# Extra filler pieces in the TensorE schedule of the layer 0 attention, in the first batch and the last

A Trainium2 kernel in raw Bass, reviewed for correctness before it was run.

## The reference

~~~python
import numpy as np
import jax
import jax.numpy as jnp
def _softmax(x, axis=-1):
    return jax.nn.softmax(x, axis=axis)
def _gelu(x):
    return jax.nn.gelu(x, approximate=True)
def _silu(x):
    return jax.nn.silu(x)
def _sigmoid(x):
    return jax.nn.sigmoid(x)
def _layernorm(x, axis=-1, eps=1e-05):
    m = jnp.mean(x, axis=axis, keepdims=True)
    v = jnp.var(x, axis=axis, keepdims=True)
    return (x - m) / jnp.sqrt(v + eps)
def _scatter_add(tgt, idx, src, axis=0):
    return tgt.at[idx].add(src)
def _segment_sum(src, seg, n):
    return jax.ops.segment_sum(src, seg, n)
kernel_name = 'mk_xattn_ffn_d2_seqx_r4_8c0225'
def setup_inputs(seed: int=0):
    np.random.seed(seed)
    _w = jnp.asarray
    def _rec_inputs():
        import jax
        import jax.numpy as jnp
        _rk = jax.random.key(seed)
        x = 7.22e-05 + 1 * jax.random.normal(jax.random.fold_in(_rk, 1), (8, 256, 512), jnp.float32)
        _lenS = 256 - jax.random.randint(jax.random.fold_in(_rk, 7), (8,), 0, max(1, 256 // 4) + 1, jnp.int32)
        _lenS2 = 256 - jax.random.randint(jax.random.fold_in(_rk, 8), (8,), 0, max(1, 256 // 4) + 1, jnp.int32)
        _ctx_512P = jax.random.normal(jax.random.fold_in(_rk, 11), (8, 16, 128), jnp.float32)
        _ctx_512c = jax.random.dirichlet(jax.random.fold_in(_rk, 511), 0.3 * jnp.ones((16,), jnp.float32), (8, 256))
        _ctx_512t = jnp.einsum('bsk,bkd->bsd', _ctx_512c, _ctx_512P)
        _ctx_512t = _ctx_512t * jax.lax.rsqrt(jnp.mean(jnp.square(_ctx_512t)) + 1e-12) * 0.953939
        ctx_512 = -0.000514642 + 1.00011 * (_ctx_512t + 0.3 * jax.random.normal(jax.random.fold_in(_rk, 611), (8, 256, 128), jnp.float32))
        return (x, ctx_512)
    x, ctx_512 = _rec_inputs()
    def _L0_xattn_setup():
        import jax, jax.numpy as jnp
        import numpy as np
        B, S, H, NH, L = (2, 512, 512, 16, 128)
        HD = H // NH
        key = jax.random.key(seed)
        k1, k2, k3, k4, k5 = jax.random.split(key, 5)
        scale = 0.02
        return {'q': jax.random.normal(k1, (B, S, H), dtype=jnp.float32), 'latent_kv': jax.random.normal(k2, (B, S, L), dtype=jnp.float32), 'Wq': jax.random.normal(k3, (H, H), dtype=jnp.float32) * scale, 'Wkv_expand': jax.random.normal(k4, (2 * H, L), dtype=jnp.float32) * scale, 'Wout': jax.random.normal(k5, (H, H), dtype=jnp.float32) * scale}
    _L0_xattn_all = _L0_xattn_setup()
    _L0_xattn_in = {k: v for k, v in _L0_xattn_all.items() if k in ('Wq', 'Wkv_expand', 'Wout')}
    del _L0_xattn_all
    def _L0_ffn_setup():
        import jax, jax.numpy as jnp
        import numpy as np
        D_MODEL = 512
        D_FF = 2048
        def _act_quant(x):
            scale = 127.0 / jnp.clip(jnp.max(jnp.abs(x), axis=-1, keepdims=True), 1e-05)
            xq = jnp.clip(jnp.round(x * scale), -128.0, 127.0) / scale
            return x + jax.lax.stop_gradient(xq - x)
        def _weight_quant(w):
            scale = 1.0 / jnp.clip(jnp.mean(jnp.abs(w)), 1e-05)
            wq = jnp.clip(jnp.round(w * scale), -1.0, 1.0) / scale
            return w + jax.lax.stop_gradient(wq - w)
        def _bitlinear(x, w):
            return jnp.einsum('bsd,fd->bsf', _act_quant(x), _weight_quant(w))
        key = jax.random.key(seed)
        k_x, k_w1, k_w2 = jax.random.split(key, 3)
        x = jax.random.normal(k_x, (4, 1024, D_MODEL), dtype=jnp.float32)
        W1 = jax.random.normal(k_w1, (D_FF, D_MODEL), dtype=jnp.float32) / np.sqrt(D_MODEL)
        W2 = jax.random.normal(k_w2, (D_MODEL, D_FF), dtype=jnp.float32) / np.sqrt(D_FF)
        return {'x': x, 'W1': W1, 'W2': W2}
    _L0_ffn_all = _L0_ffn_setup()
    _L0_ffn_in = {k: v for k, v in _L0_ffn_all.items() if k in ('W1', 'W2')}
    del _L0_ffn_all
    def _L1_xattn_setup():
        import jax, jax.numpy as jnp
        import numpy as np
        B, S, L = (2, 256, 256)
        DIM_Q, H, K, D_C, D_CQ, R = (512, 16, 128, 128, 384, 64)
        def _rope_tables(seq_len, dim, dtype):
            inv_freq = 1.0 / 10000.0 ** (jnp.arange(0, dim, 2, dtype=dtype) / dim)
            t = jnp.arange(seq_len, dtype=dtype)
            freqs = t[:, None] * inv_freq[None, :]
            sin = jnp.repeat(jnp.sin(freqs), 2, axis=-1)
            cos = jnp.repeat(jnp.cos(freqs), 2, axis=-1)
            return (sin, cos)
        def _rotate_half(x):
            h = x.shape[-1] // 2
            return jnp.concatenate([-x[..., h:], x[..., :h]], axis=-1)
        key = jax.random.key(seed)
        ks = jax.random.split(key, 8)
        s_in = 1.0 / np.sqrt(DIM_Q)
        s_k = 1.0 / np.sqrt(K)
        s_cq = 1.0 / np.sqrt(D_CQ)
        s_c = 1.0 / np.sqrt(D_C)
        return {'hidden_q': jax.random.normal(ks[0], (B, S, DIM_Q), jnp.float32), 'kv_c': jax.random.normal(ks[1], (B, L, D_C), jnp.float32), 'Wq': jax.random.normal(ks[2], (H * K, DIM_Q), jnp.float32) * s_in, 'w_kc_q': jax.random.normal(ks[3], (H, K, D_CQ), jnp.float32) * s_k, 'w_kc_kv': jax.random.normal(ks[4], (H, K, D_C), jnp.float32) * s_k, 'W_qr': jax.random.normal(ks[5], (H, D_CQ, R), jnp.float32) * s_cq / np.sqrt(R), 'W_kr': jax.random.normal(ks[6], (H, D_C, R), jnp.float32) * s_c, 'Wo': jax.random.normal(ks[7], (DIM_Q, H * K), jnp.float32) * s_k}
    _L1_xattn_all = _L1_xattn_setup()
    _L1_xattn_in = {k: v for k, v in _L1_xattn_all.items() if k in ('Wq', 'w_kc_q', 'w_kc_kv', 'W_qr', 'W_kr', 'Wo')}
    del _L1_xattn_all
    def _L1_ffn_setup():
        import jax, jax.numpy as jnp
        import numpy as np
        H = 512
        E = 8
        K = 2
        I = 16
        key = jax.random.key(seed)
        k1, k2, k3, k4 = jax.random.split(key, 4)
        B, T = (2, 1024)
        x = jax.random.normal(k1, (B, T, H), dtype=jnp.float32)
        router_w = jax.random.normal(k2, (E, H), dtype=jnp.float32) / np.sqrt(H)
        down_w = jax.random.normal(k3, (E, I, H), dtype=jnp.float32) / np.sqrt(H)
        up_w = jax.random.normal(k4, (E, H, I), dtype=jnp.float32) / np.sqrt(I)
        return {'x': x, 'router_w': router_w, 'down_w': down_w, 'up_w': up_w}
    _L1_ffn_all = _L1_ffn_setup()
    _L1_ffn_in = {k: v for k, v in _L1_ffn_all.items() if k in ('router_w', 'down_w', 'up_w')}
    del _L1_ffn_all
    return {'x': x, 'ctx_512': ctx_512, 'L0_xattn_Wq': _L0_xattn_in['Wq'], 'L0_xattn_Wkv_expand': _L0_xattn_in['Wkv_expand'], 'L0_xattn_Wout': _L0_xattn_in['Wout'], 'L0_ffn_W1': _L0_ffn_in['W1'], 'L0_ffn_W2': _L0_ffn_in['W2'], 'L1_xattn_Wq': _L1_xattn_in['Wq'], 'L1_xattn_w_kc_q': _L1_xattn_in['w_kc_q'], 'L1_xattn_w_kc_kv': _L1_xattn_in['w_kc_kv'], 'L1_xattn_W_qr': _L1_xattn_in['W_qr'], 'L1_xattn_W_kr': _L1_xattn_in['W_kr'], 'L1_xattn_Wo': _L1_xattn_in['Wo'], 'L1_ffn_router_w': _L1_ffn_in['router_w'], 'L1_ffn_down_w': _L1_ffn_in['down_w'], 'L1_ffn_up_w': _L1_ffn_in['up_w']}
def reference(x, ctx_512, L0_xattn_Wq, L0_xattn_Wkv_expand, L0_xattn_Wout, L0_ffn_W1, L0_ffn_W2, L1_xattn_Wq, L1_xattn_w_kc_q, L1_xattn_w_kc_kv, L1_xattn_W_qr, L1_xattn_W_kr, L1_xattn_Wo, L1_ffn_router_w, L1_ffn_down_w, L1_ffn_up_w):
    import jax
    import jax.numpy as jnp
    def _L0_xattn_ref(q, latent_kv, Wq, Wkv_expand, Wout):
        import jax, jax.numpy as jnp
        import numpy as np
        B, S, H, NH, L = (2, 512, 512, 16, 128)
        HD = H // NH
        b, sq, _ = q.shape
        sk = latent_kv.shape[1]
        qp = q @ Wq.T
        kv = latent_kv @ Wkv_expand.T
        k, v = jnp.split(kv, 2, axis=-1)
        qh = qp.reshape(b, sq, NH, HD).transpose(0, 2, 1, 3)
        kh = k.reshape(b, sk, NH, HD).transpose(0, 2, 1, 3)
        vh = v.reshape(b, sk, NH, HD).transpose(0, 2, 1, 3)
        inv_sqrt_d = 1.0 / jnp.sqrt(jnp.float32(HD))
        scores = jnp.einsum('bhqd,bhkd->bhqk', qh, kh) * inv_sqrt_d
        causal = jnp.tril(jnp.ones((sq, sk), dtype=bool))
        scores = jnp.where(causal, scores, jnp.finfo(scores.dtype).min)
        attn = jax.nn.softmax(scores, axis=-1)
        out = jnp.einsum('bhqk,bhkd->bhqd', attn, vh)
        out = out.transpose(0, 2, 1, 3).reshape(b, sq, H)
        return out @ Wout.T
    def _L0_ffn_ref(x, W1, W2):
        import jax, jax.numpy as jnp
        import numpy as np
        D_MODEL = 512
        D_FF = 2048
        def _act_quant(x):
            scale = 127.0 / jnp.clip(jnp.max(jnp.abs(x), axis=-1, keepdims=True), 1e-05)
            xq = jnp.clip(jnp.round(x * scale), -128.0, 127.0) / scale
            return x + jax.lax.stop_gradient(xq - x)
        def _weight_quant(w):
            scale = 1.0 / jnp.clip(jnp.mean(jnp.abs(w)), 1e-05)
            wq = jnp.clip(jnp.round(w * scale), -1.0, 1.0) / scale
            return w + jax.lax.stop_gradient(wq - w)
        def _bitlinear(x, w):
            return jnp.einsum('bsd,fd->bsf', _act_quant(x), _weight_quant(w))
        h = jax.nn.silu(_bitlinear(x, W1))
        return _bitlinear(h, W2)
    def _L1_xattn_ref(hidden_q, kv_c, Wq, w_kc_q, w_kc_kv, W_qr, W_kr, Wo):
        import jax, jax.numpy as jnp
        import numpy as np
        B, S, L = (2, 256, 256)
        DIM_Q, H, K, D_C, D_CQ, R = (512, 16, 128, 128, 384, 64)
        def _rope_tables(seq_len, dim, dtype):
            inv_freq = 1.0 / 10000.0 ** (jnp.arange(0, dim, 2, dtype=dtype) / dim)
            t = jnp.arange(seq_len, dtype=dtype)
            freqs = t[:, None] * inv_freq[None, :]
            sin = jnp.repeat(jnp.sin(freqs), 2, axis=-1)
            cos = jnp.repeat(jnp.cos(freqs), 2, axis=-1)
            return (sin, cos)
        def _rotate_half(x):
            h = x.shape[-1] // 2
            return jnp.concatenate([-x[..., h:], x[..., :h]], axis=-1)
        b, s, _ = hidden_q.shape
        l = kv_c.shape[1]
        q_hk = (hidden_q @ Wq.T).reshape(b, s, H, K)
        q_big = jnp.einsum('bshk,hkq->bshq', q_hk, w_kc_q)
        sin, cos = _rope_tables(l, D_C, kv_c.dtype)
        kv_rope = kv_c * cos[None] + _rotate_half(kv_c) * sin[None]
        q_r = jnp.einsum('bshq,hqr->bhsr', q_big, W_qr)
        k_r = jnp.einsum('bld,hdr->bhlr', kv_rope, W_kr)
        scores = jnp.einsum('bhsr,bhlr->bhsl', q_r, k_r)
        attn = jax.nn.softmax(scores, axis=-1)
        ctx_c = jnp.einsum('bhsl,bld->bhsd', attn, kv_rope)
        ctx_lat = jnp.einsum('bhsd,hkd->bshk', ctx_c, w_kc_kv)
        out = ctx_lat.reshape(b, s, H * K) @ Wo.T
        return out
    def _L1_ffn_ref(x, router_w, down_w, up_w):
        import jax, jax.numpy as jnp
        import numpy as np
        H = 512
        E = 8
        K = 2
        I = 16
        logits = jnp.einsum('bth,eh->bte', x, router_w)
        weights = jax.nn.softmax(logits, axis=-1)
        top_w, top_idx = jax.lax.top_k(weights, K)
        topk_mask = jnp.sum(jax.nn.one_hot(top_idx, E, dtype=x.dtype), axis=-2)
        gate = weights * topk_mask
        h = jnp.einsum('bth,eih->beti', x, down_w)
        a = jax.nn.silu(h)
        expert_out = jnp.einsum('beti,ehi->beth', a, up_w)
        out = jnp.einsum('beth,bte->bth', expert_out, gate)
        return out
    x = x + _L0_xattn_ref(_layernorm(x, axis=-1), ctx_512, L0_xattn_Wq, L0_xattn_Wkv_expand, L0_xattn_Wout)
    x = x + _L0_ffn_ref(_layernorm(x, axis=-1), L0_ffn_W1, L0_ffn_W2)
    x = x + _L1_xattn_ref(_layernorm(x, axis=-1), ctx_512, L1_xattn_Wq, L1_xattn_w_kc_q, L1_xattn_w_kc_kv, L1_xattn_W_qr, L1_xattn_W_kr, L1_xattn_Wo)
    x = x + _L1_ffn_ref(_layernorm(x, axis=-1), L1_ffn_router_w, L1_ffn_down_w, L1_ffn_up_w)
    return x
_drawn_inputs = setup_inputs
def setup_inputs(seed=0):
    import zlib
    import numpy as np
    out = dict(_drawn_inputs(seed))
    spreads = {}
    factors = {'L0_xattn_Wq': 26.167}
    for name, (base, spread) in spreads.items():
        noise = np.random.default_rng([zlib.crc32(name.encode()), seed]).standard_normal(out[name].shape)
        drawn = base * np.exp(spread * noise) if base else spread * noise
        out[name] = jnp.asarray(drawn.astype(out[name].dtype))
    for name, factor in factors.items():
        out[name] = (out[name] * factor).astype(out[name].dtype)
    return out
~~~

## The kernel before

This version passed the check below.

Parts that the change does not touch are left out, as marked.

~~~python
from contextlib import ExitStack
import concourse.bass as bass
from concourse import mybir
F32 = mybir.dt.float32
F32R = mybir.dt.float32r
BF16 = mybir.dt.bfloat16
U32 = mybir.dt.uint32
U16 = mybir.dt.uint16
ALU = mybir.AluOpType
ACT = mybir.ActivationFunctionType
AX = mybir.AxisListType
P = 128
B, S, D = 8, 256, 512
TPB = S // P
TILES = B * TPB
DC = D // P
CTX = 128
DMA = 16
EPS = 1e-5
H0, HD0 = 16, 32
GROUPS = H0 // 4
F = 2048
FC = F // P
MAGIC = 1.5 * 2.0 ** 23
H1, R1 = 16, 64
PAIRS = H1 // 2
E, EI = 8, 16
G = E * EI
def products(pe, out, pairs, start=True, stop=True):
    last = None
    for n, (lh, ll, rh, rl) in enumerate(pairs):
        pe.matmul(out, ll, rh, start=start and n == 0, stop=False)
        pe.matmul(out, lh, rl, start=False, stop=False)
        last = pe.matmul(out, lh, rh, start=False, stop=stop and n == len(pairs) - 1)
    return last
def keep_awake(pe, out, left, right, n):
    for _ in range(n):
        pe.matmul(out, left, right, start=True, stop=True)
def f32(ap):
    return ap.bitcast(F32)
class Memory:
    def __init__(self, nc, phase):
        self.nc, self.phase, self.stack = nc, phase, ExitStack()
    def __enter__(self):
        self.stack.__enter__()
        return self
    def __exit__(self, *a):
        return self.stack.__exit__(*a)
    def sb(self, name, shape, dt=F32):
        return self.stack.enter_context(self.nc.sbuf_tensor(f"{self.phase}_{name}", shape, dt))
    def ps(self, name, shape, dt=F32):
        return self.stack.enter_context(self.nc.psum_tensor(f"{self.phase}_{name}", shape, dt))
    def sem(self, name):
        return self.stack.enter_context(self.nc.semaphore(f"{self.phase}_{name}"))
    def block(self):
        return self.nc.Block()
class Store:
    UNIT = 4 * 1024
    def __init__(self, nc, memory, units):
        self.nc, self.offset = nc, -(-nc.sbuf_base // 32) * 32
        memory.sb("store", [P, units * self.UNIT // 4])
    def place(self, name, start, shape, dt=F32):
        return self.nc.alloc_sbuf_tensor_at(name, shape, dt, offset=self.offset + start * self.UNIT)[:]
def tile_stats(dve, x_tile, stats, mean_var):
    dve.bn_stats(stats, x_tile)
    dve.drain()
    return dve.bn_aggr(mean_var, stats)
def inverse_deviations(nc, phase, mv, rstd, loads=(), scale=1.0):
    with Memory(nc, phase) as m:
        var = m.sb("var", [P, TILES])
        dev = m.sb("dev", [P, TILES])
        sq = m.sb("sq", [P, TILES])
        var_ready, dev_ready = m.sem("var_ready"), m.sem("dev_ready")
        with m.block() as block:
            @block.sync
            def _(sp):
                for dst, src, arrived in loads:
                    sp.dma_start(dst, src).then_inc(arrived, DMA)
            @block.vector
            def _(dve):
                dve.tensor_scalar(var[:, :], mv[:, :, 1], EPS, None, ALU.add).then_inc(var_ready, 1)
                dve.wait_ge(dev_ready, 1)
                dve.reciprocal(rstd[:, :], dev[:, :])
                dve.drain()
                dve.tensor_tensor(sq[:, :], rstd[:, :], rstd[:, :], ALU.mult)
                dve.drain()
                dve.tensor_tensor(sq[:, :], sq[:, :], var[:, :], ALU.mult)
                dve.drain()
                dve.tensor_scalar(sq[:, :], sq[:, :], -0.5 * scale, 1.5 * scale, ALU.mult, ALU.add)
                dve.drain()
                dve.tensor_tensor(rstd[:, :], rstd[:, :], sq[:, :], ALU.mult)
            @block.scalar
            def _(act):
                act.wait_ge(var_ready, 1)
                act.activation(dev[:, :], var[:, :], ACT.Sqrt).then_inc(dev_ready, 1)
CH = 4
ACT_POS, DVE_POS = 4, 8
SUM_ACT, SUM_DVE, SIGN_AT = (4, 17), (10, 36), (9, 23)
def quantise_at(i, j):
    return 20 + j if i == 0 else 47 + j if j < 2 else 48 + j
def pool_deviations(pool, mv, rstd, var, sq, power, tiles, scale=1.0):
    pool.tensor_scalar(var[:, :], mv[:, tiles, 1], EPS, None, ALU.add)
    pool.drain()
    pool.tensor_tensor(rstd[:, tiles], var[:, :], power[:, :], ALU.pow)
    pool.drain()
    pool.tensor_tensor(sq[:, :], rstd[:, tiles], rstd[:, tiles], ALU.mult)
    pool.drain()
    pool.tensor_tensor(sq[:, :], sq[:, :], var[:, :], ALU.mult)
    pool.drain()
    pool.tensor_scalar(sq[:, :], sq[:, :], -0.5 * scale, 1.5 * scale, ALU.mult, ALU.add)
    pool.drain()
    pool.tensor_tensor(rstd[:, tiles], rstd[:, tiles], sq[:, :], ALU.mult)
    return pool.drain()
STEPS0 = [["S0", "lnt0+", "pv2'", "T3'", "proj0"],
          ["S1", "pv3'", "proj1", "out0'", "T0"],
          ["S2", "v0", "out1'", "pv0", "proj2", "T1"],
          ["S3", "lnt1+", "v1", "pv1", "proj3", "T2"]]
BEGIN0 = ["lnt0", "lnt1", "proj0", "proj1"]
FIRST0 = [["S0", "proj2'", "proj3'", "lnt0~", "lnt1~", "v0'", "v1'"],
          ["S1", "proj0", "proj1", "T0"],
          ["S2", "v0", "pv0", "proj2", "T1"],
          ["S3", "lnt0+", "lnt1+", "v1", "pv1", "proj3", "T2"]]
END0 = ["fill0", "pv2'", "T3'", "pv3'", "out0'", "xt0", "xt1", "out1'"]
MEANS0 = {(2, 1): ["S1", "pv3'", "proj1", "out0'", "mean0", "T0"], (5, 2): ["S2", "v0", "out1'", "pv0", "mean1", "proj2", "T1"]}
BANKS0 = 4
def steps_of_layer0():
    for x in BEGIN0:
        yield x.rstrip("0123"), 0, int(x[-1])
    for b in range(B + 1):
        slots = [END0] if b == B else FIRST0 if b == 0 else STEPS0
        for n, slot in enumerate(slots):
            for x in MEANS0.get((b, n), slot):
                kind, i = x.rstrip("'~+0123"), int(x.strip("'~+")[-1])
                own = b + (1 if kind in ("proj", "v") or "~" in x else 0) + (2 if "+" in x else 0) - (1 if "'" in x else 0)
                if kind in ("xt", "fill"):
                    own = 0
                if not 0 <= own < B:
                    continue
                if kind == "mean":
                    own = 0
                for part in (("TY", "TZ", "TX") if kind == "T" else (kind,)):
                    yield part, own, i
def layer0_attention(nc, io, X, mv, rstd, ident, identb, store, w1, w2, w_mean, early):
    SCALE = float(HD0) ** -0.5
    with Memory(nc, "a") as m:
        wq_h, wq_l, wo_h, wo_l = (store.place(name, at, [P, DC, D], F32R)
                                  for name, at in (("wq0_h", 8), ("wq0_l", 10), ("wo0_h", 14), ("wo0_l", 16)))
        wkv_h, wkv_l = store.place("wkv0_h", 12, [P, 2 * D], F32R), store.place("wkv0_l", 13, [P, 2 * D], F32R)
        mask = m.sb("mask", [P, 4, P], BF16)
        wq_raw, wo_raw = (store.place(name, at, [P, DC, D]) for name, at in (("wq0_raw", 0), ("wo0_raw", 3)))
        wkv_raw = store.place("wkv0_raw", 2, [P, 2 * D])
        var, sq, power = m.sb("var", [P, TPB]), m.sb("sq", [P, TPB]), m.sb("power", [P, TPB])
        first_stats = m.sb("first_stats", [P, TILES, 6])
        loads = [(0, 1), (1, 2)] + [(TPB * b, TPB * b + TPB) for b in range(1, B)]
        x_in, wq_in = [m.sem(f"x_in{i}") for i in range(len(loads))], [m.sem(f"wq_in{c}") for c in range(DC)]
        wkv_in, wo_in = [m.sem(f"wkv_in{i}") for i in range(2)], m.sem("wo_in")
        ident_in, mask_in, identb_made = m.sem("ident_in"), m.sem("mask_in"), m.sem("identb_made")
        wq_hi, wq_lo, wkv_hi, k_lo, v_lo, wo_hi, wo_lo = (
            m.sem(n) for n in ("wq_hi", "wq_lo", "wkv_hi", "k_lo", "v_lo", "wo_hi", "wo_lo"))
        measured, wq_lo_pool, y0_ready = m.sem("measured"), m.sem("wq_lo_pool"), m.sem("y0_ready")
        first_var, first_sq = m.sb("first_var", [P, TPB]), m.sb("first_sq", [P, TPB])
        first_var_ready, first_root_ready = m.sem("first_var_ready"), m.sem("first_root_ready")
        w_raw = [store.place(f"w{i + 1}_raw", 0, [P, CH * F]) for i in range(2)]
        w_src = (io["w1"].rearrange("(c p) n -> p c n", p=P), io["w2"].rearrange("(k c p) n -> k p c n", p=P, k=CH))
        w_in = [[m.sem(f"w{i + 1}_in{k}") for k in range(CH)] for i in range(2)]
        ones, part, total, limit = (m.sb("ones", [P, P]), m.sb("part", [P, 2, 12]), m.sb("total", [P, 2]), m.sb("limit", [P, 2]))
        thrown = store.place("w_thrown", 25, [P, 2 * D], BF16)
        ones_ready, act_summed, w_summed, crossed, limit_ready, signed, quantised, restated = (
            m.sem(n) for n in ("ones_ready", "act_summed", "w_summed", "crossed", "limit_ready", "signed", "quantised", "restated"))
        def quantised_part(i, start, width):
            k, at = start // F, start % F
            flat = w1[:, k, :] if i == 0 else w2[k].rearrange("p c n -> p (c n)")
            return flat[:, at:at + width]
        y = store.place("y0", 26, [P, TPB, D])
        blank, blanked = store.place("blank", 5, [P, S], BF16), m.sem("blanked")
        early_xq, early_xqT, early_s1 = early
        early_yr = store.place("early_yr", 27, [P, D])
        early_amax, early_unit, early_scale = (m.sb(n, [P, TPB]) for n in ("early_amax", "early_unit", "early_scale"))
        early_rstd_ready, early_quant, early_turned = m.sem("early_rstd_ready"), m.sem("early_quant"), m.sem("early_turned")
        yT_h = m.sb("yT_h0", [P, DC, S], F32R)[:], store.place("a_yT_h1", 19, [P, DC, S], F32R)
        yT_l = m.sb("yT_l0", [P, DC, S], F32R)[:], store.place("a_yT_l1", 20, [P, DC, S], F32R)
        ctx_raw = [m.sb(f"ctx_raw{i}", [P, S]) for i in range(2)]
        cT_h = [m.sb(f"cT_h{i}", [P, S], F32R) for i in range(2)]
        cT_l = [m.sb(f"cT_l{i}", [P, S], F32R) for i in range(2)]
        qk_h, qk_l = m.sb("qk_h", [P, 2, GROUPS, S], F32R), m.sb("qk_l", [P, 2, GROUPS, S], F32R)
        V = [store.place(f"V0_{i}", at, [P, TPB, D]) for i, at in enumerate((27, 18))]
        neg_max, sums, inv = (m.sb(n, [P, 2, 2, 2]) for n in ("neg_max", "sums", "inv"))
        probs = [m.sb(f"probs{i}", [P, 4, 3 * P]) for i in range(2)]
        pT = m.sb("pT", [P, 4, 3 * P])
        c_h, c_l = m.sb("c_h", [P, 4, S], F32R), m.sb("c_l", [P, 4, S], F32R)
        stats = m.sb("stats", [P, TPB, 6])
        s = m.ps("s", [P, 4, D])
        work = [m.ps(f"work{i}", [P, D]) for i in range(BANKS0)]
        ctx_in, ctx_hi, ctx_lo = m.sem("ctx_in"), m.sem("ctx_hi"), m.sem("ctx_lo")
        y_ready, y_turned, y_hi, y_lo = (m.sem(n) for n in ("y_ready", "y_turned", "y_hi", "y_lo"))
        projected, proj_hi, proj_lo = m.sem("projected"), m.sem("proj_hi"), m.sem("proj_lo")
        valued, v_moved = m.sem("valued"), m.sem("v_moved")
        scored, maxed, exped, inverted, normed = (m.sem(n) for n in ("scored", "maxed", "exped", "inverted", "normed"))
        p_turned, k0_copied, k1_copied = m.sem("p_turned"), m.sem("k0_copied"), m.sem("k1_copied")
        weighted, c_hi, c_lo = m.sem("weighted"), m.sem("c_hi"), m.sem("c_lo")
        put_out, added = m.sem("put_out"), m.sem("added")
        steps = [step for step in steps_of_layer0()]
        pieces = [step for step in steps if step[0] != "S"]
        bank_of = {piece: n % BANKS0 for n, piece in enumerate(pieces)}
        held_by = {piece: pieces[n - BANKS0] for n, piece in enumerate(pieces) if n >= BANKS0}
        with m.block() as block:
            @block.sync
            def _(sp):
                x_tiles = io["x"].rearrange("(t p) d -> p t d", p=P)
                wq, wo = (io[name].rearrange("(c p) n -> p c n", p=P) for name in ("wq0", "wo0"))
                def load_x(i):
                    tiles = slice(*loads[i])
                    sp.dma_start(X[:, tiles, :], x_tiles[:, tiles, :]).then_inc(x_in[i], DMA)
                def load_context(b):
                    if b >= 2:
                        sp.wait_ge(ctx_lo, b - 1)
                    sp.dma_start(ctx_raw[b % 2][:, :], io["ctxT"][:, b * S:(b + 1) * S]).then_inc(ctx_in, DMA)
                def load_w2(k):
                    sp.wait_ge(quantised, 4 * (k + 1))
                    sp.dma_start(w_raw[1][:, k * F:(k + 1) * F].rearrange("p (c n) -> p c n", c=FC // CH), w_src[1][k]
                                 ).then_inc(w_in[1][k], DMA)
                load_x(0)
                load_x(1)
                sp.dma_start(ident[:, :], io["ident"]).then_inc(ident_in, DMA)
                for c in range(DC):
                    sp.dma_start(wq_raw[:, c, :], wq[:, c, :]).then_inc(wq_in[c], DMA)
                load_context(0)
                for i in range(2):
                    half = slice(i * D, (i + 1) * D)
                    sp.dma_start(wkv_raw[:, half], io["wkv0"][:, half]).then_inc(wkv_in[i], DMA)
                sp.dma_start(mask[:].bitcast(U16), io["mask"].rearrange("p (q k) -> p q k", q=4)).then_inc(mask_in, DMA)
                load_x(2)
                sp.wait_ge(ctx_in, DMA)
                load_context(1)
                for i in range(3, len(loads)):
                    load_x(i)
                sp.dma_start(wo_raw, wo).then_inc(wo_in, DMA)
                sp.wait_ge(ctx_in, 2 * DMA)
                load_context(2)
                sp.wait_ge(ctx_in, 3 * DMA)
                load_context(3)
                sp.wait_ge(wq_lo, DC - 1)
                sp.wait_ge(wq_lo_pool, 1)
                sp.wait_ge(y_turned, 1)
                sp.wait_ge(k_lo, 1)
                sp.wait_ge(v_lo, 1)
                sp.wait_ge(mask_in, DMA)
                sp.wait_ge(wo_lo, DC)
                for k in range(CH):
                    sp.dma_start(w_raw[0][:, k * F:(k + 1) * F], w_src[0][:, k, :]).then_inc(w_in[0][k], DMA)
                for b in range(4, B):
                    sp.wait_ge(ctx_in, b * DMA)
                    load_context(b)
                    if b >= B - 2:
                        load_w2(b - (B - 2))
                load_w2(2)
                load_w2(3)
            @block.tensor
            def _(pe):
                def take_bank(piece):
                    if piece in held_by:
                        kind, b, i = held_by[piece]
                        slot = b * 4 + i
                        if kind == "lnt":
                            pe.wait_ge(y_lo, b * TPB + i + 1)
                        elif kind == "proj":
                            pe.wait_ge(proj_lo, slot + 1)
                        elif kind == "v":
                            pe.wait_ge(v_moved, b * TPB + i + 1)
                        elif kind == "pv":
                            pe.wait_ge(c_lo, slot + 1)
                        elif kind == "out":
                            pe.wait_ge(added, b * TPB + i + 1)
                        elif kind == "mean":
                            pe.wait_ge(limit_ready, i + 1)
                        elif kind == "fill":
                            pass
                        elif kind == "TX":
                            pe.wait_ge(k1_copied, slot + 1)
                        else:
                            pe.wait_ge(k0_copied, 2 * slot + (1 if kind == "TY" else 2))
                    return work[bank_of[piece]]
                def scores(b, i):
                    slot = b * 4 + i
                    pe.wait_ge(proj_lo, slot + 1)
                    if slot == 0:
                        pe.wait_ge(identb_made, 1)
                        pe.wait_ge(mask_in, DMA)
                    if slot > 0:
                        pe.wait_ge(exped, 2 * slot)
                    for t, width in enumerate((P, S)):
                        out, tok, keys = slice(t * P, t * P + width), slice(t * P, (t + 1) * P), slice(0, width)
                        for n, (q, k) in enumerate(((qk_l, qk_h), (qk_h, qk_l), (qk_h, qk_h))):
                            for h in range(4):
                                rows = slice(32 * h, 32 * h + 32)
                                pe.matmul(s[:, h, out], q[rows, 0, i, tok], k[rows, 1, i, keys], start=t == 0 and n == 0,
                                          stop=False, tile_position=(32 * h, 0))
                    for q in range(4):
                        for h in range(4):
                            rows, tok = slice(32 * h, 32 * h + 32), slice(32 * q, 32 * q + 32)
                            last = pe.matmul(s[tok, h, 0:4 * P].rearrange("p (t k) -> p t k", t=2)[:, :, 0:P], identb[rows, rows],
                                             mask[rows, q, :].unsqueeze(1).broadcast_to([32, 2, P]), start=False, stop=True,
                                             tile_position=(32 * h, 32 * q))
                    last.then_inc(scored, 1)
                def turn_y(b, i, out):
                    if b == 0:
                        pe.wait_ge(ident_in, DMA)
                        pe.wait_ge(y0_ready, i + 1)
                    else:
                        pe.wait_ge(y_ready, (b - 1) * TPB + i + 1)
                    for c in range(DC):
                        last = pe.transpose(out[:, c * P:(c + 1) * P], y[:, i, c * P:(c + 1) * P], ident[:, :])
                    last.then_inc(y_turned, 1)
                def project(b, i, out):
                    h, l, ch, cl = yT_h[b % 2], yT_l[b % 2], cT_h[b % 2], cT_l[b % 2]
                    if i == 0:
                        pe.wait_ge(y_lo, (b + 1) * TPB)
                        if b == 0:
                            pe.wait_ge(wq_lo, DC - 1)
                            pe.wait_ge(wq_lo_pool, 1)
                    cols = slice(i * P, (i + 1) * P)
                    products(pe, out[:, 0:S], [(wq_h[:, c, cols], wq_l[:, c, cols], h[:, c, :], l[:, c, :])
                                               for c in range(DC)])
                    if i == 0:
# ... lines 325 to 888 left out
def layer0_feed_forward(nc, io, X, mv, rstd, ident, identb, w1, w2, mean, early, ahead, ahead_in, midT, mid):
    with Memory(nc, "b") as m:
# ... lines 891 to 894 left out
        EARLY = TPB
# ... lines 896 to 911 left out
        HALF, PB = FC // 2, D // P
# ... lines 913 to 1093 left out
def score_weights(nc, A_h, A_l, ahead, mid, ident, identb, loads, kr, kr_h, kr_l, kr_in, tokens_and_context):
    with Memory(nc, "cw") as w:
        wq = ahead[0]
        AT = w.sb("AT", [P, PAIRS, D])
# ... lines 1098 to 1101 left out
        PB = D // P
# ... lines 1103 to 1159 left out
def layer1_attention(nc, io, X, mv, rstd, ident, identb, store, ahead, mid, expert_raw, expert_in, first):
    with Memory(nc, "c") as m:
# ... lines 1162 to 1219 left out
        LASTP = PAIRS - 1
        VO_BANKS = [acc[0], acc[1], turn[0], turn[1]] * 2 + [acc[0], acc[1], turn[0], acc[0], acc[1], acc[0], acc[1], acc[0]]
        VO_FIRST, VO_NEXT, VO_SLOT = range(0, 3), range(3, 7), (range(7, 12), range(12, 16))
# ... lines 1223 to 1546 left out
def layer1_experts(nc, out_dram, X, mv, rstd, ident, iota, first):
    GE, WIDTH = G + E, 256
    UP = 3
# ... lines 1550 to 1756 left out
def program(nc, io, out):
    with Memory(nc, "g") as g:
        X = g.sb("x", [P, TILES, D])
# ... lines 1760 to 1783 left out
def arrays(x, ctx_512, L0_xattn_Wq, L0_xattn_Wkv_expand, L0_xattn_Wout, L0_ffn_W1, L0_ffn_W2, L1_xattn_Wq, L1_xattn_w_kc_q,
# ... lines 1785 to 1798 left out
    return {
# ... lines 1800 to 1805 left out
        "mask": np.tile(np.where(causal, 0, 0xFF00).astype(np.uint16).reshape(4, 32, P).transpose(1, 0, 2).reshape(32, 4 * P), (4, 1)),
# ... lines 1807 to 1818 left out
        "iota": np.tile(np.arange(E, dtype=np.float32), (P, 1)),
    }
def kernel(**inputs):
# ... lines 1822 to 1826 left out
    io = {n: nc.dram_tensor(f"in_{n}", a.shape, mybir.dt.from_np(a.dtype), kind="ExternalInput").ap()
          for n, a in placed.items()}
    out = nc.dram_tensor("out", (B * S, D), F32, kind="ExternalOutput").ap()
# ... lines 1830 to 1833 left out
~~~

## The change

The change puts four more "fill" pieces into the layer 0 attention schedule: two in the first batch's slots 1 and 2, and two in the last batch's slots 1 and 2. There TensorE has too little real work and its clock would be gated down. A fill takes the next working bank in the rotation and runs matmuls whose result nobody reads, as "fill0" already does at the end of the layer. The order of the real pieces is unchanged; only the bank rotation and the bank waits derived from it move.

~~~diff
--- before.py
+++ after.py
@@ -116,13 +116,14 @@
           ["S2", "v0", "out1'", "pv0", "proj2", "T1"],
           ["S3", "lnt1+", "v1", "pv1", "proj3", "T2"]]
 BEGIN0 = ["lnt0", "lnt1", "proj0", "proj1"]
 FIRST0 = [["S0", "proj2'", "proj3'", "lnt0~", "lnt1~", "v0'", "v1'"],
-          ["S1", "proj0", "proj1", "T0"],
-          ["S2", "v0", "pv0", "proj2", "T1"],
+          ["S1", "proj0", "proj1", "T0", "fill1"],
+          ["S2", "v0", "pv0", "proj2", "fill2", "T1"],
           ["S3", "lnt0+", "lnt1+", "v1", "pv1", "proj3", "T2"]]
 END0 = ["fill0", "pv2'", "T3'", "pv3'", "out0'", "xt0", "xt1", "out1'"]
-MEANS0 = {(2, 1): ["S1", "pv3'", "proj1", "out0'", "mean0", "T0"], (5, 2): ["S2", "v0", "out1'", "pv0", "mean1", "proj2", "T1"]}
+MEANS0 = {(2, 1): ["S1", "pv3'", "proj1", "out0'", "mean0", "T0"], (5, 2): ["S2", "v0", "out1'", "pv0", "mean1", "proj2", "T1"],
+          (7, 1): ["S1", "pv3'", "out0'", "T0", "fill3"], (7, 2): ["S2", "fill4", "out1'", "pv0", "T1"]}
 BANKS0 = 4
 def steps_of_layer0():
     for x in BEGIN0:
         yield x.rstrip("0123"), 0, int(x[-1])
~~~

## The check

The check is the build for the chip, then a run in the instruction-level simulator with its race detector on. The run must end, and the outputs must be finite and agree with the reference within bounds. The ways it can end:

A. it passes
B. a data race: two accesses to the same memory (SBUF, PSUM or DRAM) that nothing orders, a PSUM bank conflict among them
C. a semaphore race: a wait that different increments can meet, or an increment or clear that is not ordered with a wait and can change what the wait sees
D. deadlock or hang: instructions wait on each other for ever, whether the build finds the cycle, the simulator stops, or the run times out
E. NaN or inf turns up in an output or on the way
F. wrong values: finite, but they differ from the reference by more than the check allows
G. a read of memory that was never written or still holds another tile's data, or an access out of bounds
H. the build refuses the kernel: no space, an operand or instruction that the hardware rules do not allow, or a check of the builder such as low-precision accumulation
I. the chip stops the program with an error

## The review, before the run

**Generated order.** For b=7 the new lists drop only names that `if not 0 <= own < B` already skipped: "proj1", "v0" and "proj2" with own 8. Real pieces keep their order in every slot. `own` is forced to 0 for "fill", so the keys ("fill", 0, 0..4) are distinct and `bank_of` and `held_by` have no collisions.

**Banks, first batch.** The numbering is lnt, lnt, proj, proj = 0..3, and slot 0 = 4..9. Slot 1 is proj(1,0) 10, proj(1,1) 11, TY/TZ/TX(0,0) 12–14, fill1 15. Slot 2 is v(1,0) 16, pv(0,0) 17, proj(1,2) 18, fill2 19, TY/TZ/TX(0,1) 20–22. lnt(2,0) is 23.
- fill1 waits for proj(1,1): `proj_lo >= 6`.
- v(1,0) waits for TY(0,0), pv(0,0) for TZ, proj(1,2) for TX.
- fill2 and lnt(2,0) follow a fill, so `pass` applies. Bank 3 was already freed by fill1's wait, and everything in it since is TensorE in program order.
- TY(0,1) waits `v_moved >= 3`, TZ waits `c_lo >= 1`, TX waits `proj_lo >= 7`.

From lnt(2,1) on, every holder is the same piece as before.

**Banks, last batch.** fill3 waits for out0 of batch 6, `added >= 13`. fill4 waits for TY(7,0), out1 for TZ and pv0 for TX. TY and TZ of slot (7,1) follow fills. TX waits `added >= 14`, as before. Each fill writes its bank only after the last reader's semaphore, so no bank is overwritten early.

**Deadlock.** A fill takes a bank, so a real piece may wait for one only two or three real pieces earlier, or before the next S.
- fill1 needs proj1 released before S2. The steady slot 1 already has TX waiting for proj1 before S2.
- fill3 needs out0 released before S2. Slot (2,1) with "mean0" already makes TX wait for out0 before S2.
- TZ waiting for a pv matches pv3 to TZ in steady slot 1.
- TX waiting for the proj just before it matches proj1, out0, TY, TZ, TX.

All of the patterns listed here passed already, provided the consumers take the pieces in order.

**Background work.** `SUM_ACT`, `SIGN_AT` and `quantise_at` fit slot or half-slot numbers. mean0 is slot 9 and mean1 slot 22; `quantise_at` ends at 63, the second half of slot 31. `part` has 12 = 4 + 8 columns; `ACT_POS` and `DVE_POS` look like slots and half-slots a batch. Inserted pieces should not shift them.

**Single buffers.** `pT`, `c_h` and `qk_h` rely on TensorE order (pv before the next T, out1 before pv0, S before proj). That order is unchanged.

**PSUM bits.** `keep_awake` uses `start=True`, which the Trainium skill's "PSUM — Partial Sum Buffer" says clears the written bits over the bank in the quadrants written. A following group begins with its own start, so leftovers do not leak.

**Least trusted.** The operands of the fill body are not shown. `blank` sits at unit 5, inside `w_raw` (units 0–7), in chunk 2. SP loads w1 there after `sp.wait_ge(y_turned, 1)`, which no fill precedes. If a fill read `blank`, fill2 would race that DMA. If it waited for a late re-clearing of `blank`, fill1 would hang. If it read `w1`, batch 0 would find it unwritten.

Against the first: at fill0 `blank` holds raw w2 fp32 bits. Read as bf16 these would contain NaN patterns, and the earlier version passed. Alone, the `y_turned` wait covers a use of `blank` before the first transpose only. Constants such as `identb` and `mask` are the natural operands, and TensorE waits for both in `scores` at slot 0, before any fill.

**Numerics.** No value path changes.

Chances: A 0.70, B 0.09, C 0.02, D 0.10, E 0.02, F 0.02, G 0.03, H 0.02, I 0.00.

Forecast: A

## The result

The version deadlocked.

~~~text
DeadlockException: Deadlock detected!
simulate(): machine quiescent with 49 timeline(s) still parked — deadlock:
  core 0 I-3247: parked on DeviceAcquire { device: Engine { engine: PE, component: WAIT_STAGE }, role: OTHER, parts: DeviceParts { mask: 65535, mode: 0 } }
  core 0 I-3247: parked on SemWait { wait: SyncWait { sync_type: semaphore, id: 169, ant_name: Some("a_normed"), wait_mode: sem_ge_imm, wait_value: Some(66), wait_reg: None }, receive_overhead_ns: 29 }
  core 0 I-3248: parked on DeviceAcquire { device: Engine { engine: PE, component: WAIT_STAGE }, role: OTHER, parts: DeviceParts { mask: 65535, mode: 0 } }
  core 0 I-3249: parked on DeviceAcquire { device: Engine { engine: PE, component: WAIT_STAGE }, role: OTHER, parts: DeviceParts { mask: 65535, mode: 0 } }
  core 0 I-3250: parked on DeviceAcquire { device: Engine { engine: PE, component: WAIT_STAGE }, role: OTHER, parts: DeviceParts { mask: 65535, mode: 0 } }
  core 0 I-3252: parked on DeviceAcquire { device: Engine { engine: PE, component: WAIT_STAGE }, role: OTHER, parts: DeviceParts { mask: 65535, mode: 0 } }
  core 0 I-3253: parked on DeviceAcquire { device: Engine { engine: PE, component: WAIT_STAGE }, role: OTHER, parts: DeviceParts { mask: 65535, mode: 0 } }
  core 0 I-3254: parked on DeviceAcquire { device: Engine { engine: PE, component: WAIT_STAGE }, role: OTHER, parts: DeviceParts { mask: 65535, mode: 0 } }
  core 0 I-3255: parked on DeviceAcquire { device: Engine { engine: PE, component: WAIT_STAGE }, role: OTHER, parts: DeviceParts { mask: 65535, mode: 0 } }
  core 0 I-4144: parked on SemWai
~~~

## The repair

A later version passed the same check. Against the failing version:

~~~diff
--- before.py
+++ after.py
@@ -116,19 +116,19 @@
           ["S2", "v0", "out1'", "pv0", "proj2", "T1"],
           ["S3", "lnt1+", "v1", "pv1", "proj3", "T2"]]
 BEGIN0 = ["lnt0", "lnt1", "proj0", "proj1"]
 FIRST0 = [["S0", "proj2'", "proj3'", "lnt0~", "lnt1~", "v0'", "v1'"],
           ["S1", "proj0", "proj1", "T0", "fill1"],
           ["S2", "v0", "pv0", "proj2", "fill2", "T1"],
           ["S3", "lnt0+", "lnt1+", "v1", "pv1", "proj3", "T2"]]
 END0 = ["fill0", "pv2'", "T3'", "pv3'", "out0'", "xt0", "xt1", "out1'"]
 MEANS0 = {(2, 1): ["S1", "pv3'", "proj1", "out0'", "mean0", "T0"], (5, 2): ["S2", "v0", "out1'", "pv0", "mean1", "proj2", "T1"],
-          (7, 1): ["S1", "pv3'", "out0'", "T0", "fill3"], (7, 2): ["S2", "fill4", "out1'", "pv0", "T1"]}
+          (7, 1): ["S1", "pv3'", "out0'", "T0", "fill3"]}
 BANKS0 = 4
 def steps_of_layer0():
     for x in BEGIN0:
         yield x.rstrip("0123"), 0, int(x[-1])
     for b in range(B + 1):
         slots = [END0] if b == B else FIRST0 if b == 0 else STEPS0
         for n, slot in enumerate(slots):
             for x in MEANS0.get((b, n), slot):
                 kind, i = x.rstrip("'~+0123"), int(x.strip("'~+")[-1])
~~~

## Why

**The fault.** It lies in how `steps_of_layer0` parses the new name "fill4". The line is `kind, i = x.rstrip("'~+0123"), int(x.strip("'~+")[-1])`. The strip set holds the digits 0 to 3 and no 4.

- "fill0" to "fill3" become the kind "fill". "fill4" keeps its digit, so its kind is the string "fill4", with `i = 4`.
- The test `if kind in ("xt", "fill"):` does not match, so `own` is not set to 0. It stays at `b`, which is 7.
- `if not 0 <= own < B:` lets 7 through, and `(kind,)` yields the piece ("fill4", 7, 4).

**The arithmetic.** Wherever the code forms `slot = b * 4 + i`, this piece gives 7 * 4 + 4 = 32. Real slots run from 0 to 31.

The shown chain in `take_bank` tests each kind by equality and sends every unknown kind to its last branch. That branch treats the piece as a turn of probabilities: `pe.wait_ge(k0_copied, 2 * slot + (1 if kind == "TY" else 2))`. The same formula for slot 32 gives 2 * 32 + 2 = 66, the value in the message: `a_normed`, `wait_value: Some(66)`.

TensorE's own dispatch over the pieces is left out above. The value fits a dispatch whose fall-through branch is also the turn, waiting on `normed` with that formula. With two increments a slot, 8 * 4 slots end at 64, so 66 is never reached.

**Order.** In TensorE's program for batch 7, slot 2, "S2" comes first, then "fill4", then out1 of batch 6, pv0 and T1, and later "S3" of batch 7. TensorE is the waiter, stopped at "fill4". No holder exists: the increments it asks for belong to a slot 32 that no "S" piece scores. Everything later in TensorE's program queues behind it, which fits the parked `I-3248` to `I-3250` and `I-3252` to `I-3255` in the wait stage, and engines that need later TensorE work would wait in turn.

**A second trap lies behind the first.** The piece four places after "fill4" is TZ of batch 7, slot 1: fill4, out, pv, TY, TZ. Its `held_by` entry is ("fill4", 7, 4), so `take_bank` would wait for `k0_copied` at 66. The shown waits on that semaphore stop at 64 for slot 31, so this one would presumably never be met either. The run did not get there.

**The repair.** It removes the single entry `(7, 2): ["S2", "fill4", "out1'", "pv0", "T1"]`. The slot falls back to `STEPS0[2]`, whose extra "v0" and "proj2" have `own` 8 and are skipped. No piece of kind "fill4" is left, so both bad waits go.

This cures the kernel as written and does not merely silence the check. It leaves the parser as it was: a name whose digit is from 4 to 9 would keep that digit in its kind again.

"fill1", "fill2" and "fill3" stay in the version that passed. They, their bank rotation and the shorter list for (7, 1) have nothing to do with the fault.

**Not settled.** Widening the strip set to all ten digits while keeping a fill in (7, 2) is not run. The bodies of the dispatch and of the other engines' programs are not shown.

## On a chip

The wait would also hang a chip: it asks a semaphore for a count that, at two increments a slot, the program never produces, and no timing changes that. The Trainium skill's "Debugging Trainium Hangs" lists unsatisfiable semaphore waits as a cause of kernel hangs, which end in an execution timeout; the count of two a slot is inferred from the formula and the message.

## The review in hindsight

The step that went wrong is: "`own` is forced to 0 for "fill", so the keys ("fill", 0, 0..4) are distinct and `bank_of` and `held_by` have no collisions." It assumed that "fill4" parses to the kind "fill". The line that decides this, `x.rstrip("'~+0123")`, is printed in full, and running it by hand on each of the four new names shows that the digit 4 survives. Every other name in the schedule has a digit from 0 to 3, so "fill4" was the first to leave the set.

The later work on the last batch's slot 2 then used a piece that does not exist; the counts for the first batch and for fill3 did not depend on it. "TY and TZ of slot (7,1) follow fills" took the `pass` branch for TZ's wait on "fill4". The shown `else` branch gives `k0_copied` 2 * 32 + 2 = 66, past the 64 of slot 31. That number alone would have pointed to D from visible code, without the hidden dispatch.

The least trust went to the operands of the fill body, which the repair leaves untouched for "fill0" to "fill3". The counts for fill1 to fill3 are consistent with the run of the repaired version, which passed.

## What to carry to other kernels

When a change adds names to a table that code parses, run the parser by hand on every new name, character by character, and write down the tuple it yields. Look for a digit or suffix that no earlier name used. Then follow that tuple through each chain of kind tests: a final `else` that stands for a real kind can turn an unknown name into waits for work that does not exist. Compare each resulting wait value with the most the semaphore can reach.
